# A change to a kernel

A Trainium2 kernel in raw Bass. Each change is traced through the code before it is run; then its result is given, and at the end why.

## The inputs

From the reference program:

~~~python
kernel_name = 'mk_prb_d1_jaxref_r4_b4c94a'
~~~

The reference program's inputs, by name, type and shape:

~~~text
L0_attn_x: float32 [4, 2048, 256]
L0_attn_Wq: float32 [256, 256]
L0_attn_bq: float32 [256]
L0_attn_Wk: float32 [256, 256]
L0_attn_bk: float32 [256]
L0_attn_Wv: float32 [256, 256]
L0_attn_bv: float32 [256]
L0_attn_Wp: float32 [256, 256]
L0_attn_bp: float32 [256]
L0_attn_bias_table: float32 [499, 16]
L0_attn_temperature: float32 [1]
L0_ffn_w1: float32 [1024, 256]
L0_ffn_b1: float32 [1024]
L0_ffn_w2: float32 [256, 1024]
L0_ffn_b2: float32 [256]
~~~

## The kernel

This version passes the check below. Parts that the changes do not touch are left out, as marked.

~~~python
from contextlib import ExitStack
import concourse.bass as bass
from concourse import mybir
ALU = mybir.AluOpType
ACT = mybir.ActivationFunctionType
# ... lines 6 to 11 stand in the diff
HDIM = EMB // HEADS
HIDDEN = 1024
TABLE = 499
EPS = 1e-5
KT = EMB // P
HT = HIDDEN // P
CHUNK = 512
TPC = CHUNK // P
CHUNKS = BATCH * TOKENS // CHUNK
CPB = TOKENS // CHUNK
NHEAD = BATCH * HEADS
QT = TOKENS // P
PARTS = 3
PAIRS = 6
SROWS = PAIRS * HDIM
MROWS = SROWS + PARTS
SLOTS = 3
VCOLS = 32
STEPS = QT
HALVES = 2
AHEAD = 4
FIRST_KEY = TOKENS - CHUNK
ORDER = "0m1m2v3"
WWIDE = CHUNK + 3 * P
# ... lines 36 to 41 stand in the diff
ALL_CHUNKS = QT * CPB
ALL_UNITS = QT * HALVES
ATT_STEP, PEAK_STEP = 3, STEPS - AHEAD + 2
ATT_AT, PEAK_AT = CPB * (ATT_STEP - 1), CPB * (PEAK_STEP - 1)
def place_of(chunk):
    return chunk + (chunk >= ATT_AT) + (chunk >= PEAK_AT)
ATT_PLACE, PEAK_PLACE, FIRST_PEAK_PLACE = ATT_AT, PEAK_AT + 1, -1 - CPB
# ... lines 49 to 54 stand in the diff
    engine.wait_ge(sem, value)
def build(nc, x, wq, bq, wk, bk, wv, bv, wp, bp, table, temperature, w1, b1, w2, b2, out):
    with ExitStack() as ctx:
        def sb(name, shape, dt=F32):
            return ctx.enter_context(nc.sbuf_tensor(name, shape, dt))
        def sem(name):
            return ctx.enter_context(nc.semaphore(name))
        parts_dram = nc.dram_tensor("parts_dram", [2, PARTS, BATCH * EMB, TOKENS], BF16).ap()
        base_dram = nc.dram_tensor("base_dram", [BATCH * TOKENS, EMB], F32).ap()
        delta_dram = nc.dram_tensor("delta_dram", [2, HEADS, DELTA], F32).ap()
        ident = sb("ident", [P, P])
        ident16 = sb("ident16", [P, P], BF16)
        scale = sb("scale", [P, 1])
        wproj = sb("wproj", [P, KT, EMB])
        vo = sb("vo", [P, NHEAD, QT, HDIM])
# ... lines 70 to 77 stand in the diff
        bq_col = sb("bq_col", [P, KT])
        bk_col = sb("bk_col", [P, KT])
# ... lines 80 to 87 stand in the diff
        std = sb("std", [P, TPC])
        rstd = sb("rstd", [P, TPC])
        eps_col = sb("eps_col", [P, 1])
# ... lines 91 to 98 stand in the diff
        base = sb("base", [P, TPC, EMB])
        stack_room = sb("stack_room", [P, 2, SLOTS, TOKENS], BF16)
        q_stack = stack_room[:, 0]
# ... lines 102 to 125 stand in the diff
        o_t = xt
        base_in = x_in
        ps = ctx.enter_context(nc.psum_tensor("ps", [P, 8, CHUNK], F32))
        w_loaded = sem("w_loaded")
        consts = sem("consts")
        ident_ok = sem("ident_ok")
        setup_step = sem("setup_step")
        signs_ok = sem("signs_ok")
        alpha2_turned = sem("alpha2_turned")
        sign_turned = sem("sign_turned")
        sign_copied = sem("sign_copied")
        table_turned = sem("table_turned")
        delta_ok = sem("delta_ok")
        delta_stored = sem("delta_stored")
        x_loaded = sem("x_loaded")
        ln_step = sem("ln_step")
        var_ok = sem("var_ok")
        std_ok = sem("std_ok")
        xn_ok = sem("xn_ok")
        xt_turned = sem("xt_turned")
# ... lines 146 to 151 stand in the diff
        h_taken = sem("h_taken")
        y_ready = sem("y_ready")
        y_taken = [sem("y_taken0"), sem("y_taken1")]
        split_step = sem("split_step")
        split_ok = sem("split_ok")
        base_step = sem("base_step")
        base_ok = sem("base_ok")
# ... lines 159 to 178 left out
        att_turned = sem("att_turned")
# ... lines 180 to 188 left out
        x_rows = x.rearrange("b (g t p) c -> p (b g) t c", t=TPC, p=P)
        out_rows = out.rearrange("b (g t p) c -> p (b g) t c", t=TPC, p=P)
        base_rows = base_dram.rearrange("(g t p) c -> p g t c", t=TPC, p=P)
        LOADS = 15
        TURNS = 2 * HT * KT
        block = ctx.enter_context(nc.Block())
        @block.sync
        def _(sp):
# ... lines 197 to 200 left out
            sp.dma_start(x_in[:, 0], x_rows[:, 0]).then_inc(x_loaded, 16)
            sp.dma_start(w1_raw, w1.rearrange("(t p) c -> p t c", p=P)).then_inc(w_loaded, 16)
            sp.dma_start(w2_raw, w2.rearrange("(t p) c -> p t c", p=P)).then_inc(w_loaded, 16)
            sp.dma_start(table_in[:, 0:3], table[0:3 * P, :].rearrange("(t p) h -> p t h", p=P)).then_inc(w_loaded, 16)
            sp.dma_start(table_in[0:TABLE - 3 * P, 3], table[3 * P:TABLE, :]).then_inc(w_loaded, 16)
            sp.dma_start(scale[:, :], row(temperature)).then_inc(w_loaded, 16)
            sp.dma_start(b1_col[:, :], b1.rearrange("(t p) -> p t", p=P),
                         allow_slow_non_contiguous=True).then_inc(w_loaded, 16)
            sp.dma_start(bq_col[:, :], bq.rearrange("(t p) -> p t", p=P),
                         allow_slow_non_contiguous=True).then_inc(w_loaded, 16)
            sp.dma_start(bk_col[:, :], bk.rearrange("(t p) -> p t", p=P),
                         allow_slow_non_contiguous=True).then_inc(w_loaded, 16)
            sp.dma_start(bv_row[:, :], row(bv)).then_inc(w_loaded, 16)
            sp.dma_start(b2_row[:, :], row(b2)).then_inc(w_loaded, 16)
            sp.dma_start(bp_row[:, :], row(bp)).then_inc(w_loaded, 16)
            sp.dma_start(wq_sb[:], weight(wq)).then_inc(w_loaded, 16)
            sp.dma_start(wk_sb[:], weight(wk)).then_inc(w_loaded, 16)
            sp.dma_start(wv_sb[:], weight(wv)).then_inc(w_loaded, 16)
            sp.dma_start(wproj[:], weight(wp)).then_inc(w_loaded, 16)
            sp.wait_ge(delta_ok, 1)
            sp.dma_start(delta_dram[0], delta).then_inc(delta_stored, 16)
# ... lines 222 to 228 stand in the diff
                for i in range(ITEMS):
                    sp.wait_ge(split_ok, ITEMS * c + i + 1)
                    dst = parts_dram[i // KT, :, bass.ds(rows + (i % KT) * P, P), bass.ds(cols, CHUNK)]
                    sp.dma_start(dst.rearrange("a r c -> r a c"), qk_part[:, i % 2]).then_inc(part_stored[i % 2], 16)
            def store_base(c):
# ... lines 234 to 246 stand in the diff
            sp.wait_ge(base_stored, 16 * CHUNKS)
            def load_stack(n):
                slot = n % SLOTS
                at_least(sp, stack_loaded, 16 * 12 * n)
                at = 0
                for a in range(PARTS):
                    k = PARTS - a
                    for j in range(k):
                        sp.dma_start(q_stack[at + j * HDIM:at + (j + 1) * HDIM, bass.ds(slot, 1), :],
                                     parts_dram[0, a, bass.ds(n * HDIM, HDIM), :]).then_inc(stack_loaded, 16)
                    for j in range(k):
                        sp.dma_start(k_stack[at + j * HDIM:at + (j + 1) * HDIM, bass.ds(slot, 1), :],
                                     parts_dram[1, j, bass.ds(n * HDIM, HDIM), :]).then_inc(stack_loaded, 16)
                    at += k * HDIM
            def toeplitz(which, n, width):
                r = delta_dram[which, bass.ds(n % HEADS, 1), 0:width]
                return bass.AP(tensor=r.tensor, offset=r.offset, ap=[[1, P], [1, width]])
            def load_bias_max(n):
                if not isinstance(n, int) or n > 0:
                    sp.wait_ge(unit_done, ALL_UNITS * (n - 1) + 4 * HALVES)
                sp.dma_start(bias_max[:, :], toeplitz(0, n, WWIDE)).then_inc(bias_max_loaded, 16)
            def load_bias_exp(n):
                at_least(sp, scores_biased, 4 * n)
                sp.dma_start(bias_exp[:, :], toeplitz(1, n, CHUNK)).then_inc(bias_exp_loaded, 16)
            def load_peak(n):
                sp.wait_ge(peak_copied, n + 1)
                dst = q_stack[SROWS:MROWS, bass.ds(n % SLOTS, 1), :].rearrange("a s (t p) -> a (s t) p", p=P)
                sp.dma_start(dst, peak_rows[:, :]).then_inc(peak_loaded, 16)
# ... lines 275 to 293 left out
            def load_base(g, j):
                sp.dma_start(base_in[:, j], base_rows[:, bass.ds(g, 1)]).then_inc(base_loaded[j], 16)
            def store_out(g, j):
                sp.wait_ge(out_ok, g + 1)
                sp.dma_start(out_rows[:, bass.ds(g, 1)], base_in[:, j]).then_inc(out_stored[j], 16)
            load_base(0, 0)
            load_base(1, 1)
            with sp.Fori(0, CHUNKS // 2 - 1) as r:
# ... lines 302 to 305 left out
            for j in range(2):
                store_out(CHUNKS - 2 + j, j)
            for j in range(2):
                sp.wait_ge(out_stored[j], 16 * (CHUNKS // 2))
        @block.tensor
        def _(pe):
            pe.wait_ge(ident_ok, 2)
            pe.wait_ge(w_loaded, 16 * LOADS)
            for t in range(4):
# ... lines 315 to 331 stand in the diff
                    at_least(pe, xt_ok, KT * c - KT + k + 1)
                    for t in range(TPC):
                        last = pe.transpose(ps[:, k, t * P:(t + 1) * P], xn[:, t, k * P:(k + 1) * P], ident[:, :])
# ... lines 335 to 397 stand in the diff
                first, final = (isinstance(n, int) and n == k for k in (0, NHEAD - 1))
                if before == ATT_PLACE and not first:
                    pe.wait_ge(att_ok, n)
                elif before == PEAK_PLACE and not final:
                    pe.wait_ge(peak_copied, n + 2)
                elif before == FIRST_PEAK_PLACE and first:
                    pe.wait_ge(peak_copied, 1)
                else:
                    if before in (ATT_PLACE, PEAK_PLACE):
                        before -= 3
                    if before >= -CPB:
                        pe.wait_ge(exp_done, ALL_CHUNKS * n + CPB + CHUNK_AT[before] + 1)
            def unit(n, s, half):
                if s == 0 and half == 0:
                    pe.wait_ge(stack_loaded, 16 * 12 * (n + 1))
                at_least(pe, unit_done, ALL_UNITS * n + HALVES * s + half - 1)
                for j in range(2):
                    at = (2 * half + j) * CHUNK
                    last = pe.matmul(ps[:, MAX_BANKS[half] + j, :],
                                     q_stack[0:SROWS, bass.ds(n % SLOTS, 1), s * P:(s + 1) * P],
                                     k_stack[0:SROWS, bass.ds(n % SLOTS, 1), at:at + CHUNK], start=True, stop=True)
# ... lines 419 to 424 left out
            def turn_att(n):
# ... lines 426 to 434 left out
                last.then_inc(att_turned, 1)
# ... lines 436 to 443 left out
            def times_v(n, kt):
                pe.wait_ge(exp_done, ALL_CHUNKS * n + CPB * (kt + 1))
# ... lines 446 to 491 left out
            def turn_o(g):
                pe.wait_ge(o_copied, g + 1)
                for k in range(KT):
                    at_least(pe, ot_ok[k], g)
                    for t in range(TPC):
                        last = pe.transpose(ps[:, k, t * P:(t + 1) * P], o_in[:, t, k * P:(k + 1) * P], ident[:, :])
                    last.then_inc(o_turned, 1)
            def project(g):
                for k in range(KT):
                    pe.wait_ge(ot_ok[k], g + 1)
                for j in range(2):
                    at_least(pe, out_ok, g)
                    for t in range(2):
                        for k in range(KT):
                            tile = 2 * j + t
                            last = pe.matmul(ps[:, 2 + j, t * EMB:(t + 1) * EMB], o_t[:, k, tile * P:(tile + 1) * P],
# ... lines 508 to 510 left out
            project(0)
            with pe.Fori(1, CHUNKS) as g:
                turn_o(g)
                project(g)
        @block.scalar
        def _(act):
            def turned_signs(b):
# ... lines 518 to 529 stand in the diff
            def take_xt(c):
                at_least(act, qkv_ready, 6 * c)
                at_least(act, xt_parts_ok, KT * c)
# ... lines 533 to 555 stand in the diff
                    act.wait_ge(scores_ready, ALL_CHUNKS * n + CPB * kt + c + 1)
                    if c == 0 and kt >= QT - 4:
                        act.wait_ge(scores_biased, 4 * n + kt - (QT - 4) + 1)
                    place = place_of(CPB * (kt - 1) + c)
                    act.activation(exps[:, kt % 2, c * CHUNK:(c + 1) * CHUNK], ps[:, bank_at(place), :],
# ... lines 561 to 567 stand in the diff
                at_least(act, peak_loaded, 16 * n)
                early = isinstance(n, int) and n == 0
                bank = bank_at(FIRST_PEAK_PLACE if early else PEAK_PLACE)
                act.activation(peak_rows[:, :], ps[:, bank, :].bitcast(BF16)[0:PARTS * QT, 0:P],
                               ACT.Copy).then_inc(peak_copied, 1)
            def head(n, first=False, ahead=True, more=True):
                for kt in range(1, STEPS + 1):
                    if kt == 1 and not first:
# ... lines 576 to 580 left out
                    elif more:
# ... lines 582 to 584 left out
            head(0, first=True)
            with act.Fori(1, NHEAD - 1) as n:
                head(n)
            head(NHEAD - 1, ahead=False, more=False)
            take_att(NHEAD - 1)
            act.wait_ge(att_ok, NHEAD)
            def copy_o(g):
                at_least(act, o_turned, KT * g)
                for t in range(TPC):
                    last = act.activation(o_in[:, t, :].rearrange("p (h d) -> p h d", h=HEADS),
                                          vo[:, bass.ds((g // CPB) * HEADS, HEADS),
                                             bass.ds((g % CPB) * TPC + t, 1), :].rearrange("p h o d -> p h (o d)"),
                                          ACT.Copy)
                last.then_inc(o_copied, 1)
            copy_o(0)
            with act.Fori(1, CHUNKS) as g:
                copy_o(g)
        @block.vector
        def _(dve):
            count = [0]
            def link(ins):
# ... lines 606 to 652 stand in the diff
                dve.wait_ge(ln_step, steps + TPC)
                dve.memset(wait_here[:, :], 0.0)
                for t in range(TPC):
                    last = dve.bn_aggr(moments[:, t, :], stats[:, t, :])
                last.then_inc(var_ok, 1)
                dve.wait_ge(std_ok, c + 1)
                dve.reciprocal(rstd[:, :], std[:, :]).then_inc(ln_step, 1)
                dve.wait_ge(ln_step, steps + TPC + 1)
                at_least(dve, xt_turned, KT * c)
                for t in range(TPC):
                    last = dve.tensor_scalar(xn[:, t, :], x_in[:, slot, t, :].rearrange("p a c -> p (a c)"),
                                             moments[:, t, 0:1], rstd[:, t:t + 1], ALU.subtract, ALU.mult)
                last.then_inc(xn_ok, 1)
# ... lines 666 to 724 stand in the diff
            def units(n, s):
                if s == 0:
                    at_least(dve, peak_ok, n)
                for half in range(HALVES):
                    dve.wait_ge(unit_ready, ALL_UNITS * n + HALVES * s + half + 1)
                    bank = MAX_BANKS[half]
                    if s < 4 and half == 1:
                        dve.tensor_reduce(peaks[:, s, 2:3], ps[:, bank, :], AX.X, ALU.max)
# ... lines 733 to 735 left out
                        top = P * s + CHUNK - 1
                        stop = top - CHUNK
                        rev = bias_max[:, top:(stop if stop >= 0 else None):-1]
                        src = ps[:, bank + 1, :]
                        dve.tensor_tensor_reduce(out=src, in0=src, in1=rev, scale=1.0, scalar=-3.0e38,
                                                 op0=ALU.add, op1=ALU.max,
                                                 accum_out=peaks[:, s, 3:4]).then_inc(unit_done, 1)
                    else:
                        dve.tensor_reduce(peaks[:, s, 2 * half:2 * half + 2], ps[:, bank:bank + 2, :],
                                          AX.X, ALU.max).then_inc(unit_done, 1)
            def take_max(n):
                dve.wait_ge(unit_done, ALL_UNITS * (n + 1))
                at_least(dve, peak_split, n)
                dve.tensor_reduce(peak[:, :], peaks[:, :, :], AX.X, ALU.max).then_inc(peak_ok, 1)
            def bias_scores(n, kt):
# ... lines 751 to 753 left out
                dve.wait_ge(scores_ready, ALL_CHUNKS * n + CPB * kt + 1)
                width = P * (t + 1)
                bank = bank_at(place_of(CPB * (kt - 1)))
                dve.tensor_tensor(ps[:, bank, 0:width], ps[:, bank, 0:width], bias_exp[:, width - 1::-1],
                                  ALU.add).then_inc(scores_biased, 1)
            def normalise(n):
                dve.wait_ge(att_turned, n + 1)
                att = ps[:, bank_at(ATT_PLACE), :].rearrange("p (t c d) -> p t c d", t=TPC, c=CPB)
                dve.reciprocal(rden[:, :, :], att[:, :, :, HDIM]).then_inc(rden_ok, 1)
                dve.wait_ge(rden_ok, n + 1)
                dst = vo[:, bass.ds(n, 1), :, :].rearrange("p n (c t) d -> p t (n c) d", t=TPC)
# ... lines 765 to 792 left out
            def sum_out(r):
                for i in range(2):
                    g = 2 * r + i
                    at_least(dve, proj_ready, 2 * g)
                    for k in range(KT):
                        dve.wait_ge(o_turned, KT * g + k + 1)
                        dve.tensor_copy(o_t[:, k, :], ps[:, k, :]).then_inc(ot_ok[k], 1)
                    dve.wait_ge(base_loaded[i], 16 * (r + 1))
                    for j in range(2):
                        dve.wait_ge(proj_ready, 2 * g + j + 1)
                        dst = base_in[:, i, 2 * j:2 * j + 2, :].rearrange("p t c -> p (t c)")
                        last = dve.tensor_tensor(dst, ps[:, 2 + j, :], dst, ALU.add)
                    last.then_inc(out_ok, 1)
            sum_out(0)
            with dve.Fori(1, CHUNKS // 2) as r:
                sum_out(r)
        @block.gpsimd
        def _(pool):
            def convert(out, in_):
                shape = list(in_.shape)
                zero = zeros[:, 0:1] if len(shape) == 2 else zeros[:, None, 0:1]
                return pool.tensor_tensor(out, in_, zero.to_broadcast(shape), ALU.add)
            for m in (ident, ident16):
                pool.memset(m[:, :], 0.0).then_inc(split_step, 1)
            pool.memset(peak_parts[:], 0.0).then_inc(ones_ok, 1)
            pool.memset(zeros[:, :], 0.0).then_inc(split_step, 1)
            pool.wait_ge(split_step, 3)
            for m in (ident, ident16):
                pool.affine_select(out=m[:, :], in_=m[:, :], compare_op=ALU.not_equal, fill=1.0, base=0,
# ... lines 822 to 830 stand in the diff
                pool.tensor_tensor(base[:], base[:], b2_row[:, None, :].to_broadcast([P, TPC, EMB]),
                                   ALU.add).then_inc(base_ok, 1)
            def split_qk(c):
                for i in range(ITEMS):
# ... lines 835 to 841 stand in the diff
                    pool.tensor_tensor(qk_rest[:, s, :], qk_val[:, s, :], qk_part[:, s, 0, :],
                                       ALU.subtract).then_inc(split_step, 1)
                    pool.wait_ge(split_step, done + 2)
                    convert(qk_part[:, s, 1, :], qk_rest[:, s, :]).then_inc(split_step, 1)
                    pool.wait_ge(split_step, done + 3)
                    pool.tensor_tensor(qk_part[:, s, 2, :], qk_rest[:, s, :], qk_part[:, s, 1, :],
# ... lines 848 to 855 stand in the diff
                rows = slice(8 * part, 8 * part + 8)
                convert(v_ones[:, rows, 0:HDIM],
                                 vo[:, bass.ds(n, 1), rows, :].rearrange("p n t d -> p (n t) d")).then_inc(v_copied, 1)
            def split_peak(n):
                pool.wait_ge(peak_ok, n + 1)
                at_least(pool, peak_turned, n)
                steps = 4 * n
                pool.tensor_tensor(neg_peak[:, 0, :], zeros[:, :], peak[:, :], ALU.subtract).then_inc(peak_step, 1)
# ... lines 864 to 866 left out
                pool.tensor_tensor(neg_peak[:, 1, :], neg_peak[:, 0, :], peak_parts[:, 0, :],
                                   ALU.subtract).then_inc(peak_step, 1)
# ... lines 869 to 871 left out
                pool.tensor_tensor(peak_parts[:, 2, :], neg_peak[:, 1, :], peak_parts[:, 1, :],
                                   ALU.subtract).then_inc(peak_split, 1)
            pool.wait_ge(qkv_taken, 6 * CHUNKS)
# ... lines 875 to 898 left out
~~~

## The check

Each version is built for the chip and then run in the instruction-level simulator with its race detector on. The run must end, and the outputs must be finite and agree with the reference within bounds. A version can fail by a data race, a semaphore race, a deadlock, NaN or inf, wrong values, a read of memory that it has not written, or a refusal by the build. The simulator fills memory that was never written with NaN and refuses most reads of bytes that still belong to an earlier tile.

## Change 1, to the kernel above

~~~diff
--- before.py
+++ after.py
@@ -6,6 +6,7 @@
 AX = mybir.AxisListType
 F32 = mybir.dt.float32
 BF16 = mybir.dt.bfloat16
+F16 = mybir.dt.float16
 P = 128
 BATCH, TOKENS, EMB = 4, 2048, 256
 HEADS = 16
@@ -36,6 +37,10 @@
 REV = CHUNK + P - 2
 DELTA = 1024
 ITEMS = 2 * KT
+LOW = 2.0 ** 11
+X_SLOTS = 3
+MADE = [("q", 0), ("q", 1), ("v", 0), ("v", 1), ("k", 0), ("k", 1)]
+SPLIT = [i for i, (what, _) in enumerate(MADE) if what != "v"]
 TURN_BANKS = (0, 1, 2)
 ATT_BANK = 3
 MAX_BANKS = (4, 6)
@@ -49,6 +54,9 @@
 CHUNK_AT = {place_of(c): c for c in range(-CPB, ALL_CHUNKS)}
 def bank_at(place):
     return TURN_BANKS[place % 3]
+def high_half(x):
+    v = x.bitcast(BF16)
+    return v[(slice(None),) * (len(v.shape) - 1) + (slice(1, None, 2),)]
 def at_least(engine, sem, value):
     if isinstance(value, int) and value <= 0:
         return
@@ -70,8 +78,9 @@
         wq_sb = sb("wq_sb", [P, KT, EMB])
         wk_sb = sb("wk_sb", [P, KT, EMB])
         wv_sb = sb("wv_sb", [P, KT, EMB])
-        sign1 = sb("sign1", [P, KT, HIDDEN], BF16)
-        sign2 = sb("sign2", [P, HT, EMB])
+        sign1 = sb("sign1", [P, KT, HIDDEN], F16)
+        sign1_low = sb("sign1_low", [P, KT, HIDDEN], F16)
+        sign2 = sb("sign2", [P, HT, EMB], BF16)
         alpha1 = sb("alpha1", [P, HT])
         alpha2 = sb("alpha2", [P, KT])
         alpha2_row = sb("alpha2_row", [P, EMB])
@@ -80,8 +89,7 @@
         b1_col = sb("b1_col", [P, HT])
         bv_row = sb("bv_row", [P, EMB])
         b2_row = sb("b2_row", [P, EMB])
-        bp_row = sb("bp_row", [P, EMB])
-        x_in = sb("x_in", [P, 2, TPC, EMB])
+        x_in = sb("x_in", [P, X_SLOTS, TPC, EMB])
         stats = sb("stats", [P, TPC, 6])
         wait_here = sb("wait_here", [P, 1])
         moments = sb("moments", [P, TPC, 2])
@@ -91,8 +99,10 @@
         xn = sb("xn", [P, TPC, EMB])
         xt = sb("xt", [P, KT, CHUNK])
         xt_rest = sb("xt_rest", [P, KT, CHUNK])
-        xt_parts = sb("xt_parts", [P, PARTS, KT, CHUNK], BF16)
+        xt_high = sb("xt_high", [P, KT, CHUNK], F16)
+        xt_low = sb("xt_low", [P, KT, CHUNK], F16)
         hid = sb("hid", [P, HT, CHUNK])
+        hid_low = sb("hid_low", [P, HT, CHUNK], BF16)
         qk_val = sb("qk_val", [P, 2, CHUNK])
         qk_rest = sb("qk_rest", [P, 2, CHUNK])
         qk_part = sb("qk_part", [P, 2, PARTS, CHUNK], BF16)
@@ -102,24 +112,27 @@
         k_stack = stack_room[:, 1]
         exps = sb("exps", [P, 2, TOKENS])
         v_ones = sb("v_ones", [P, QT, VCOLS])
-        bias_max = sb("bias_max", [P, WWIDE])
-        bias_exp = sb("bias_exp", [P, CHUNK])
+        bias_max = xn[:].rearrange("p t c -> p (t c)")[:, 0:WWIDE]
+        bias_exp = xt[:, 0]
         peaks = sb("peaks", [P, QT, CPB])
         peak = sb("peak", [P, QT])
         zeros = sb("zeros", [P, QT])
         neg_peak = sb("neg_peak", [P, 2, QT])
         peak_parts = sb("peak_parts", [P, P // QT, QT], BF16)
         peak_rows = sb("peak_rows", [PARTS * QT, P], BF16)
-        att_t = sb("att_t", [P, CHUNK])
+        att_t = xt_rest[:, 0]
         rden = sb("rden", [P, TPC, CPB])
+        hid_rest = exps[:].rearrange("p a (b c) -> p (a b) c", c=CHUNK)
+        room = stack_room[:].rearrange("p a s t -> p (a s t)").bitcast(F32)
         w1_raw = exps[:, 0].rearrange("p (t c) -> p t c", t=HT)
         w2_raw = exps[:, 1].rearrange("p (t c) -> p t c", t=KT)
         sgn_pos = hid[:, 0:4].rearrange("p a b -> p (a b)")
         sgn_neg = hid[:, 4:8].rearrange("p a b -> p (a b)")
-        table_in = qk_val[:, 0, 0:4 * HEADS].rearrange("p (t h) -> p t h", t=4)
-        table_t = xn[0:HEADS].rearrange("p a b -> p (a b)")
-        delta = xt_rest[0:HEADS].rearrange("p a b -> p (a b)")
-        delta_rev = qk_rest[0:HEADS].rearrange("p a b -> p (a b)")
+        table_in = room[:, 4 * DELTA:4 * DELTA + 4 * HEADS].rearrange("p (t h) -> p t h", t=4)
+        table_t = room[0:HEADS, 0:DELTA]
+        delta = room[0:HEADS, DELTA:2 * DELTA]
+        delta_rev = room[0:HEADS, 2 * DELTA:3 * DELTA]
+        bp_row = room[:, 5 * DELTA:5 * DELTA + EMB]
         diag = base[:, 0:KT, 0:P]
         all_ones = base[:, KT, 0:P]
         o_in = xn
@@ -146,6 +159,8 @@
         xt_ok = sem("xt_ok")
         xt_step = sem("xt_step")
         xt_parts_ok = sem("xt_parts_ok")
+        hid_step = sem("hid_step")
+        hid_parts_ok = sem("hid_parts_ok")
         qkv_ready = sem("qkv_ready")
         qkv_taken = sem("qkv_taken")
         h_ready = sem("h_ready")
@@ -222,7 +237,7 @@
             sp.dma_start(delta_dram[1], delta_rev).then_inc(delta_stored, 16)
             sp.wait_ge(delta_stored, 32)
             def load_x(c):
-                sp.dma_start(x_in[:, bass.ds(c % 2, 1)], x_rows[:, bass.ds(c, 1)]).then_inc(x_loaded, 16)
+                sp.dma_start(x_in[:, bass.ds(c % X_SLOTS, 1)], x_rows[:, bass.ds(c, 1)]).then_inc(x_loaded, 16)
             def store_parts(c):
                 rows = (c // CPB) * EMB
                 cols = (c % CPB) * CHUNK
@@ -234,13 +249,15 @@
                 sp.wait_ge(base_ok, c + 1)
                 sp.dma_start(base_rows[:, bass.ds(c, 1)], base[:]).then_inc(base_stored, 16)
             load_x(1)
+            load_x(2)
             store_parts(0)
-            with sp.Fori(1, CHUNKS - 1) as c:
+            with sp.Fori(1, CHUNKS - 2) as c:
+                store_parts(c)
                 store_base(c - 1)
-                load_x(c + 1)
+                load_x(c + 2)
+            for c in range(CHUNKS - 2, CHUNKS):
                 store_parts(c)
-            store_base(CHUNKS - 2)
-            store_parts(CHUNKS - 1)
+                store_base(c - 1)
             store_base(CHUNKS - 1)
             for i in range(2):
                 sp.wait_ge(part_stored[i], 16 * 2 * CHUNKS)
@@ -315,17 +332,6 @@
                 rows = P if t < 3 else TABLE - 3 * P
                 last = pe.transpose(ps[0:HEADS, 7, t * P:t * P + rows], table_in[0:rows, t, :], ident[0:rows, 0:rows])
             last.then_inc(table_turned, 1)
-            pe.wait_ge(alpha2_turned, 1)
-            for k in range(KT):
-                last = pe.matmul(ps[:, 6, k * P:(k + 1) * P], all_ones, diag[:, k], start=True, stop=True)
-            last.then_inc(alpha2_turned, 1)
-            pe.wait_ge(signs_ok, 1)
-            for b in range(TURNS):
-                if b >= 4:
-                    pe.wait_ge(sign_copied, b - 3)
-                second, t = divmod(b, TURNS // 2)
-                src = sgn_pos if not second else sgn_neg
-                pe.transpose(ps[:, b % 4, 0:P], src[:, t * P:(t + 1) * P], ident[:, :]).then_inc(sign_turned, 1)
             def turn_x(c):
                 pe.wait_ge(xn_ok, c + 1)
                 for k in range(KT):
@@ -335,63 +341,88 @@
                     last.then_inc(xt_turned, 1)
             def qkv(c):
                 pe.wait_ge(xt_ok, KT * (c + 1))
-                for i in range(ITEMS + 2):
+                for i, (what, j) in enumerate(MADE):
                     if i < 4:
                         at_least(pe, h_taken, HT * c - 4 + (i + 2) % 4 + 1)
                     else:
                         pe.wait_ge(qkv_taken, 6 * c + i - 3)
                     bank = 2 + i % 4
-                    if i < ITEMS:
-                        w = wq_sb if i < KT else wk_sb
+                    if what != "v":
+                        w = wq_sb if what == "q" else wk_sb
                         for k in range(KT):
-                            last = pe.matmul(ps[:, bank, :], w[:, k, (i % KT) * P:(i % KT + 1) * P], xt[:, k, :],
+                            last = pe.matmul(ps[:, bank, :], w[:, k, j * P:(j + 1) * P], xt[:, k, :],
                                              start=(k == 0), stop=(k == KT - 1))
                     else:
                         for t in range(2):
-                            tile = 2 * (i - ITEMS) + t
+                            tile = 2 * j + t
                             for k in range(KT):
                                 last = pe.matmul(ps[:, bank, t * EMB:(t + 1) * EMB], xt[:, k, tile * P:(tile + 1) * P],
                                                  wv_sb[:, k, :], start=(k == 0), stop=(k == KT - 1))
                     last.then_inc(qkv_ready, 1)
-            def hidden(c):
-                pe.wait_ge(xt_parts_ok, KT * (c + 1))
-                for m in range(HT):
-                    i = ITEMS + 2 + m
+            def hidden(c, tiles):
+                if tiles[0] == 0:
+                    pe.wait_ge(xt_parts_ok, KT * (c + 1))
+                for m in tiles:
+                    i = len(MADE) + m
                     if m < 4:
                         pe.wait_ge(qkv_taken, 6 * c + i - 3)
                     else:
                         pe.wait_ge(h_taken, HT * c + m - 3)
                     for k in range(KT):
-                        for a in range(PARTS):
-                            last = pe.matmul(ps[:, 2 + i % 4, :], sign1[:, k, m * P:(m + 1) * P], xt_parts[:, a, k, :],
-                                             start=(k == 0 and a == 0), stop=(k == KT - 1 and a == PARTS - 1))
+                        cols = slice(m * P, (m + 1) * P)
+                        pe.matmul(ps[:, 2 + i % 4, :], sign1[:, k, cols], xt_high[:, k, :],
+                                  start=(k == 0), stop=False)
+                        last = pe.matmul(ps[:, 2 + i % 4, :], sign1_low[:, k, cols], xt_low[:, k, :],
+                                         start=False, stop=(k == KT - 1))
                     last.then_inc(h_ready, 1)
             def ffn_out(c):
-                pe.wait_ge(h_taken, HT * (c + 1))
                 for j in range(2):
-                    at_least(pe, y_taken[j], c)
+                    pe.wait_ge(y_taken[j], c + 1)
                     for t in range(2):
                         tile = 2 * j + t
+                        cols = slice(tile * P, (tile + 1) * P)
                         for m in range(HT):
-                            last = pe.matmul(ps[:, 6 + j, t * EMB:(t + 1) * EMB], hid[:, m, tile * P:(tile + 1) * P],
-                                             sign2[:, m, :], start=(m == 0), stop=(m == HT - 1))
+                            if tile == 0:
+                                pe.wait_ge(hid_parts_ok, HT * c + m + 1)
+                            parts = (high_half(hid[:, m, cols]), high_half(hid_rest[:, m, cols]), hid_low[:, m, cols])
+                            for a, h in enumerate(parts):
+                                last = pe.matmul(ps[:, 6 + j, t * EMB:(t + 1) * EMB], h, sign2[:, m, :],
+                                                 start=(m == 0 and a == 0), stop=(m == HT - 1 and a == PARTS - 1))
                     last.then_inc(y_ready, 1)
+            turn_x(0)
+            pe.wait_ge(alpha2_turned, 1)
+            for k in range(KT):
+                last = pe.matmul(ps[:, 6, k * P:(k + 1) * P], all_ones, diag[:, k], start=True, stop=True)
+            last.then_inc(alpha2_turned, 1)
+            qkv(0)
+            pe.wait_ge(signs_ok, 1)
+            pe.wait_ge(y_taken[0], 1)
+            pe.wait_ge(y_taken[1], 1)
+            for b in range(TURNS):
+                if b >= 2:
+                    pe.wait_ge(sign_copied, b - 1)
+                second, t = divmod(b, TURNS // 2)
+                src = sgn_pos if not second else sgn_neg
+                pe.transpose(ps[:, 6 + b % 2, 0:P], src[:, t * P:(t + 1) * P], ident[:, :]).then_inc(sign_turned, 1)
             pe.wait_ge(sign_copied, TURNS)
-            pe.wait_ge(consts, 1)
-            turn_x(0)
-            qkv(0)
-            hidden(0)
+            first, second = range(HT // 2), range(HT // 2, HT)
+            hidden(0, first)
+            turn_x(1)
+            hidden(0, second)
             def chunk(c):
-                turn_x(c)
+                qkv(c)
                 ffn_out(c - 1)
-                qkv(c)
-                hidden(c)
-            chunk(1)
-            with pe.Fori(2, CHUNKS) as c:
+                hidden(c, first)
+                turn_x(c + 1)
+                hidden(c, second)
+            with pe.Fori(1, CHUNKS - 1) as c:
                 chunk(c)
+            qkv(CHUNKS - 1)
+            ffn_out(CHUNKS - 2)
+            hidden(CHUNKS - 1, range(HT))
             ffn_out(CHUNKS - 1)
             for j in range(2):
-                pe.wait_ge(y_taken[j], CHUNKS)
+                pe.wait_ge(y_taken[j], CHUNKS + 1)
             pe.wait_ge(ones_ok, 3)
             def bank_free(n, place):
                 before = place - 3
@@ -518,12 +549,12 @@
                 act.wait_ge(sign_turned, b + 1)
                 second, t = divmod(b, TURNS // 2)
                 if not second:
-                    dst = sign1[:, t % KT, (t // KT) * P:(t // KT + 1) * P]
+                    cols = slice((t // KT) * P, (t // KT + 1) * P)
+                    act.activation(sign1_low[:, t % KT, cols], ps[:, 6 + b % 2, 0:P], ACT.Copy, scale=1.0 / LOW)
+                    dst = sign1[:, t % KT, cols]
                 else:
                     dst = sign2[:, t % HT, (t // HT) * P:(t // HT + 1) * P]
-                act.activation(dst, ps[:, b % 4, 0:P], ACT.Copy).then_inc(sign_copied, 1)
-            for b in range(TURNS):
-                turned_signs(b)
+                act.activation(dst, ps[:, 6 + b % 2, 0:P], ACT.Copy).then_inc(sign_copied, 1)
             def root(c):
                 act.wait_ge(var_ok, c + 1)
                 act.activation(std[:, :], moments[:, :, 1], ACT.Sqrt, bias=eps_col[:, 0:1]).then_inc(std_ok, 1)
@@ -533,23 +564,26 @@
                 for k in range(KT):
                     act.wait_ge(xt_turned, KT * c + k + 1)
                     act.activation(xt[:, k, :], ps[:, k, :], ACT.Copy).then_inc(xt_ok, 1)
-            def gelus(c, more=True):
-                at_least(act, y_ready, 2 * c)
-                for m in range(HT):
+            def gelus(c, tiles):
+                if tiles[0] == 0:
+                    at_least(act, y_ready, 2 * c)
+                for m in tiles:
                     act.wait_ge(h_ready, HT * c + m + 1)
-                    act.activation(hid[:, m, :], ps[:, 2 + (ITEMS + 2 + m) % 4, :], ACT.Gelu,
+                    act.activation(hid[:, m, :], ps[:, 2 + (len(MADE) + m) % 4, :], ACT.Gelu,
                                    bias=b1_col[:, m:m + 1], scale=alpha1[:, m:m + 1]).then_inc(h_taken, 1)
-                    if m == 3 and more:
-                        root(c + 1)
-            act.wait_ge(consts, 1)
+            def chunk(c):
+                root(c + 1)
+                gelus(c, range(HT // 2))
+                take_xt(c + 1)
+                gelus(c, range(HT // 2, HT))
             root(0)
             take_xt(0)
-            gelus(0)
+            for b in range(TURNS):
+                turned_signs(b)
+            chunk(0)
             with act.Fori(1, CHUNKS - 1) as c:
-                take_xt(c)
-                gelus(c)
-            take_xt(CHUNKS - 1)
-            gelus(CHUNKS - 1, more=False)
+                chunk(c)
+            gelus(CHUNKS - 1, range(HT))
             def exp(n, kt):
                 at_least(act, pv_done, QT * n + kt - 1)
                 for c in range(CPB):
@@ -561,7 +595,6 @@
                                    ACT.Exp).then_inc(exp_done, 1)
             def take_att(n):
                 act.wait_ge(pv_done, QT * (n + 1))
-                at_least(act, att_turned, n)
                 act.activation(att_t[:, :], ps[:, ATT_BANK, :], ACT.Copy).then_inc(att_copied, 1)
             def take_peak(n):
                 act.wait_ge(peak_turned, n + 1)
@@ -606,47 +639,9 @@
                 count[0] += 1
                 ins.then_inc(setup_step, 1)
                 dve.wait_ge(setup_step, count[0])
-            dve.memset(eps_col[:, :], EPS)
-            dve.memset(all_ones, 1.0)
-            link(dve.memset(delta[:, :], 0.0))
-            link(dve.memset(delta_rev[:, :], 0.0))
-            dve.wait_ge(w_loaded, 16 * LOADS)
-            link(dve.tensor_scalar(scale[:, :], scale[:, :], 0.1, 10.0, ALU.max, ALU.min))
-            link(dve.tensor_scalar(scale[:, :], scale[:, :], float(EMB) ** 0.5, None, ALU.mult))
-            link(dve.reciprocal(scale[:, :], scale[:, :]))
-            for t in range(HT):
-                last = dve.scalar_tensor_tensor(out=hid[:, t, 0:EMB], in0=w1_raw[:, t, :], scalar=-1.0, in1=w1_raw[:, t, :],
-                                                op0=ALU.mult, op1=ALU.max)
-            link(last)
-            link(dve.tensor_reduce(alpha1[:, :], hid[:, :, 0:EMB], AX.X, ALU.add))
-            link(dve.tensor_scalar(alpha1[:, :], alpha1[:, :], 1.0 / EMB, None, ALU.mult))
-            link(dve.scalar_tensor_tensor(out=sgn_pos, in0=exps[:, 1], scalar=-1.0, in1=exps[:, 1],
-                                          op0=ALU.mult, op1=ALU.max))
-            link(dve.tensor_reduce(alpha2[:, :], sgn_pos.rearrange("p (t c) -> p t c", t=KT), AX.X, ALU.add))
-            link(dve.tensor_scalar(alpha2[:, :], alpha2[:, :], 1.0 / HIDDEN, None, ALU.mult))
-            dve.wait_ge(ident_ok, 2)
-            for k in range(KT):
-                last = dve.tensor_scalar(diag[:, k], ident[:, :], alpha2[:, k:k + 1], None, ALU.mult)
-            link(last)
-            dve.engine_nop().then_inc(alpha2_turned, 1)
-            for raw, dst in ((exps[:, 0], sgn_pos), (exps[:, 1], sgn_neg)):
-                link(dve.tensor_scalar(dst, raw, 0.0, None, ALU.is_gt))
-                link(dve.tensor_scalar(raw, raw, 0.0, None, ALU.is_lt))
-                link(dve.tensor_tensor(dst, dst, raw, ALU.subtract))
-            dve.engine_nop().then_inc(signs_ok, 1)
-            dve.wait_ge(table_turned, 1)
-            link(dve.tensor_copy(table_t[:, 0:TABLE], ps[0:HEADS, 7, 0:TABLE]))
-            link(dve.tensor_scalar(delta[:, 0:TABLE], table_t[:, 0:TABLE], table_t[:, TABLE - 1:TABLE],
-                                   scale[0:HEADS, 0:1], ALU.subtract, ALU.mult))
-            link(dve.tensor_copy(delta_rev[:, 0:REV + 1], delta[:, REV::-1]))
-            dve.engine_nop().then_inc(delta_ok, 1)
-            dve.wait_ge(alpha2_turned, 2)
-            link(dve.tensor_copy(alpha2_row[:, :], ps[:, 6, 0:EMB]))
-            link(dve.tensor_tensor(b2_row[:, :], b2_row[:, :], bp_row[:, :], ALU.add))
-            dve.engine_nop().then_inc(consts, 1)
             def layernorm(c, steps):
                 dve.wait_ge(x_loaded, 16 * (c + 1))
-                slot = bass.ds(c % 2, 1)
+                slot = bass.ds(c % X_SLOTS, 1)
                 for t in range(TPC):
                     last = dve.bn_stats(stats[:, t, :], x_in[:, slot, t, :].rearrange("p a c -> p (a c)"))
                     last.then_inc(ln_step, 1)
@@ -666,59 +661,105 @@
             LN_STEPS = TPC + 1
             def split_xt(c):
                 at_least(dve, h_ready, HT * c)
-                done = 3 * c
                 for k in range(KT):
+                    done = 2 * (KT * c + k)
                     dve.wait_ge(xt_ok, KT * c + k + 1)
-                    dve.tensor_copy(xt_parts[:, 0, k, :], xt[:, k, :]).then_inc(xt_step, 1)
-                    dve.wait_ge(xt_step, 3 * (KT * c + k) + 1)
-                    dve.tensor_tensor(xt_rest[:, k, :], xt[:, k, :], xt_parts[:, 0, k, :], ALU.subtract).then_inc(xt_step, 1)
-                    dve.wait_ge(xt_step, 3 * (KT * c + k) + 2)
-                    dve.tensor_copy(xt_parts[:, 1, k, :], xt_rest[:, k, :]).then_inc(xt_step, 1)
-                    dve.wait_ge(xt_step, 3 * (KT * c + k) + 3)
-                    dve.tensor_tensor(xt_parts[:, 2, k, :], xt_rest[:, k, :], xt_parts[:, 1, k, :],
-                                      ALU.subtract).then_inc(xt_parts_ok, 1)
+                    dve.tensor_copy(xt_high[:, k, :], xt[:, k, :]).then_inc(xt_step, 1)
+                    dve.wait_ge(xt_step, done + 1)
+                    dve.tensor_tensor(xt_rest[:, k, :], xt[:, k, :], xt_high[:, k, :], ALU.subtract).then_inc(xt_step, 1)
+                    dve.wait_ge(xt_step, done + 2)
+                    dve.tensor_scalar(xt_low[:, k, :], xt_rest[:, k, :], LOW, None, ALU.mult).then_inc(xt_parts_ok, 1)
             def take_qkv(c):
-                for i in range(ITEMS + 2):
+                for i, (what, j) in enumerate(MADE):
                     dve.wait_ge(qkv_ready, 6 * c + i + 1)
                     src = ps[:, 2 + i % 4, :]
-                    if i < ITEMS:
-                        at_least(dve, split_ok, ITEMS * c + i - 1)
-                        b = (bq_col if i < KT else bk_col)[:, i % KT:i % KT + 1]
-                        if i < KT:
-                            dve.tensor_scalar(qk_val[:, i % 2, :], src, b, scale[:, 0:1], ALU.add,
+                    if what != "v":
+                        at = SPLIT.index(i)
+                        s = at % 2
+                        at_least(dve, split_ok, ITEMS * c + at - 1)
+                        b = (bq_col if what == "q" else bk_col)[:, j:j + 1]
+                        if what == "q":
+                            dve.tensor_scalar(qk_val[:, s, :], src, b, scale[:, 0:1], ALU.add,
                                               ALU.mult).then_inc(qkv_taken, 1)
                         else:
-                            dve.tensor_scalar(qk_val[:, i % 2, :], src, b, None, ALU.add).then_inc(qkv_taken, 1)
+                            dve.tensor_scalar(qk_val[:, s, :], src, b, None, ALU.add).then_inc(qkv_taken, 1)
                     else:
                         for t in range(2):
-                            kt = (c % CPB) * TPC + 2 * (i - ITEMS) + t
+                            kt = (c % CPB) * TPC + 2 * j + t
                             last = dve.tensor_tensor(
                                 vo[:, bass.ds((c // CPB) * HEADS, HEADS), bass.ds(kt, 1), :].rearrange("p h o d -> p h (o d)"),
                                 src[:, t * EMB:(t + 1) * EMB].rearrange("p (h d) -> p h d", h=HEADS),
                                 bv_row[:, :].rearrange("p (h d) -> p h d", h=HEADS), ALU.add)
                         last.then_inc(qkv_taken, 1)
+            def split_hid(c):
+                for m in range(HT):
+                    dve.wait_ge(h_taken, HT * c + m + 1)
+                    dve.tensor_tensor(hid_rest[:, m, :], hid[:, m, :], high_half(hid[:, m, :]),
+                                      ALU.subtract).then_inc(hid_step, 1)
+                    if m % 2:
+                        dve.wait_ge(hid_step, HT * c + m + 1)
+                        for k in (m - 1, m):
+                            dve.tensor_tensor(hid_low[:, k, :], hid_rest[:, k, :], high_half(hid_rest[:, k, :]),
+                                              ALU.subtract).then_inc(hid_parts_ok, 1)
             def take_y(c):
                 at_least(dve, base_stored, 16 * c)
                 for j in range(2):
                     dve.wait_ge(y_ready, 2 * c + j + 1)
                     dve.tensor_tensor(base[:, 2 * j:2 * j + 2, :], ps[:, 6 + j, :].rearrange("p (t c) -> p t c", t=2),
                                       alpha2_row[:, None, :].to_broadcast([P, 2, EMB]), ALU.mult).then_inc(y_taken[j], 1)
-            dve.wait_ge(delta_stored, 32)
+            dve.memset(all_ones, 1.0)
+            dve.memset(delta[:, :], 0.0)
+            dve.memset(delta_rev[:, :], 0.0)
+            link(dve.memset(eps_col[:, :], EPS))
             layernorm(0, 0)
+            dve.wait_ge(w_loaded, 16 * LOADS)
+            link(dve.tensor_scalar(scale[:, :], scale[:, :], 0.1, 10.0, ALU.max, ALU.min))
+            link(dve.tensor_scalar(scale[:, :], scale[:, :], float(EMB) ** 0.5, None, ALU.mult))
+            link(dve.reciprocal(scale[:, :], scale[:, :]))
+            link(dve.scalar_tensor_tensor(out=sgn_pos, in0=exps[:, 1], scalar=-1.0, in1=exps[:, 1],
+                                          op0=ALU.mult, op1=ALU.max))
+            link(dve.tensor_reduce(alpha2[:, :], sgn_pos.rearrange("p (t c) -> p t c", t=KT), AX.X, ALU.add))
+            link(dve.tensor_scalar(alpha2[:, :], alpha2[:, :], 1.0 / HIDDEN, None, ALU.mult))
+            dve.wait_ge(ident_ok, 2)
+            for k in range(KT):
+                last = dve.tensor_scalar(diag[:, k], ident[:, :], alpha2[:, k:k + 1], None, ALU.mult)
+            last.then_inc(alpha2_turned, 1)
+            link(dve.scalar_tensor_tensor(out=sgn_neg, in0=exps[:, 0], scalar=-1.0, in1=exps[:, 0],
+                                          op0=ALU.mult, op1=ALU.max))
+            link(dve.tensor_reduce(alpha1[:, :], sgn_neg.rearrange("p (t c) -> p t c", t=HT), AX.X, ALU.add))
+            link(dve.tensor_scalar(alpha1[:, :], alpha1[:, :], 1.0 / EMB, None, ALU.mult))
+            for raw, dst in ((exps[:, 0], sgn_pos), (exps[:, 1], sgn_neg)):
+                link(dve.tensor_scalar(dst, raw, 0.0, None, ALU.is_gt))
+                link(dve.tensor_scalar(raw, raw, 0.0, None, ALU.is_lt))
+                last = dve.tensor_tensor(dst, dst, raw, ALU.subtract)
+            last.then_inc(signs_ok, 1)
+            dve.wait_ge(table_turned, 1)
+            dve.tensor_copy(table_t[:, 0:TABLE], ps[0:HEADS, 7, 0:TABLE]).then_inc(y_taken[1], 1)
+            dve.wait_ge(y_taken[1], 1)
+            link(dve.tensor_scalar(delta[:, 0:TABLE], table_t[:, 0:TABLE], table_t[:, TABLE - 1:TABLE],
+                                   scale[0:HEADS, 0:1], ALU.subtract, ALU.mult))
+            dve.tensor_copy(delta_rev[:, 0:REV + 1], delta[:, REV::-1]).then_inc(delta_ok, 1)
+            dve.wait_ge(alpha2_turned, 2)
+            dve.tensor_copy(alpha2_row[:, :], ps[:, 6, 0:EMB]).then_inc(y_taken[0], 1)
+            dve.tensor_tensor(b2_row[:, :], b2_row[:, :], bp_row[:, :], ALU.add).then_inc(consts, 1)
             split_xt(0)
             take_qkv(0)
             layernorm(1, LN_STEPS)
+            dve.wait_ge(sign_turned, TURNS)
+            split_hid(0)
+            split_xt(1)
             def chunk(c):
-                split_xt(c)
-                take_y(c - 1)
                 take_qkv(c)
                 layernorm(c + 1, LN_STEPS * (c + 1))
+                take_y(c - 1)
+                split_hid(c)
+                split_xt(c + 1)
             chunk(1)
             with dve.Fori(2, CHUNKS - 1) as c:
                 chunk(c)
-            split_xt(CHUNKS - 1)
+            take_qkv(CHUNKS - 1)
             take_y(CHUNKS - 2)
-            take_qkv(CHUNKS - 1)
+            split_hid(CHUNKS - 1)
             take_y(CHUNKS - 1)
             dve.memset(v_ones[:, :, HDIM:VCOLS], 1.0).then_inc(ones_ok, 1)
             dve.memset(k_stack[SROWS:MROWS, :, :], 1.0).then_inc(ones_ok, 1)
@@ -822,9 +863,9 @@
                                    pattern=[[-1, P]], channel_multiplier=1).then_inc(ident_ok, 1)
             pool.wait_ge(consts, 1)
             def add_base(c):
-                slot = bass.ds(c % 2, 1)
+                slot = bass.ds(c % X_SLOTS, 1)
                 for j in range(2):
-                    pool.wait_ge(y_taken[j], c + 1)
+                    pool.wait_ge(y_taken[j], c + 2)
                 pool.tensor_tensor(base[:], base[:], x_in[:, slot].rearrange("p a t c -> p (a t) c"),
                                    ALU.add).then_inc(base_step, 1)
                 pool.wait_ge(base_step, c + 1)
@@ -835,7 +876,7 @@
                     at = ITEMS * c + i
                     s = i % 2
                     done = 3 + 3 * at
-                    pool.wait_ge(qkv_taken, 6 * c + i + 1)
+                    pool.wait_ge(qkv_taken, 6 * c + SPLIT[i] + 1)
                     at_least(pool, part_stored[s], 16 * (2 * c + i // 2))
                     convert(qk_part[:, s, 0, :], qk_val[:, s, :]).then_inc(split_step, 1)
                     pool.wait_ge(split_step, done + 1)
@@ -848,8 +889,8 @@
                                        ALU.subtract).then_inc(split_ok, 1)
             split_qk(0)
             with pool.Fori(1, CHUNKS) as c:
+                split_qk(c)
                 add_base(c - 1)
-                split_qk(c)
             add_base(CHUNKS - 1)
             def copy_v(n, part):
                 at_least(pool, pv_done, QT * n - (8 if part == 0 else 0))
~~~

### Trace

1. The hunks in order.
- F16, LOW, X_SLOTS=3, MADE, SPLIT=[0,1,4,5] and `high_half` are added.
- `sign1` becomes F16, `sign1_low` is new, `sign2` becomes BF16; `x_in` has 3 slots; `xt_high`/`xt_low` replace `xt_parts`; `hid_low` is new.
- `bias_max`→xn, `bias_exp`→xt, `att_t`→xt_rest, `hid_rest`→exps; `table_in`, `table_t`, `delta`, `delta_rev`, `bp_row`→stack_room.
- Semaphores `hid_step` and `hid_parts_ok` are new.
- sp: `load_x(2)` goes early and the stores are reordered.
- PE: signs go to banks 6/7, qkv order is q,v,k, hidden is halved, ffn_out has three parts.
- ACT: signs after `take_xt(0)`, chunk reordered, `at_least(act, att_turned, n)` removed.
- DVE: setup after `layernorm(0)`, `split_hid` added, y_taken starts one higher.
- Pool: x slots mod 3, y_taken c+2, SPLIT offsets, add_base after split_qk.

2. Space. Growth is sign1_low 4096, x_in 4096, hid_low 8192. Savings are sign2 4096, bp_row 1024, xt parts 2048, bias_max 3584, bias_exp 2048, att_t 2048. Net +1536 B. The printed large buffers come to about 206,000 B (vo 65536, stack 24576, hid and exps 32768, x_in 12288, and so on). The Trainium skill's SBUF page gives about 208 KiB, 212,992 B, so some 6 KiB or more remains.

3. `room` is 2·3·2048 bf16 = 6144 fp32. table_t is 0..1023, delta 1024..2047, delta_rev 2048..3071, table_in 4096..4159, bp_row 5120..5375: disjoint and in range. DVE reads bp_row after `w_loaded` 240. `load_stack` overwrites the room only after `sp.wait_ge(base_stored, 16 * CHUNKS)`, and sp itself waited `delta_stored` 32. The k_stack memset is later on DVE, after DVE's bp_row read and after PE's table_in read (`table_turned`). Closed.

4. Are the other aliases still live when overwritten? bias_max and bias_exp load after that same base_stored wait, which follows base_ok, y_taken, y_ready and thereby every PE read of xn and xt. copy_o writes xn after `att_ok` NHEAD, after DVE's last bias read. hid_rest in exps is first written after DVE's own last raw sign read; exp writes exps after scores_ready, which PE issues after `ffn_out`. All ordered.

5. Start-up deadlock? PE runs the table turn, `turn_x(0)`, `alpha2_turned` 1, the alpha2 matmul (value 2), `qkv(0)`, then `signs_ok`, y_taken[0], y_taken[1]. DVE runs `layernorm(0)`, which needs ACT `root(0)` (ACT's first work); it then raises alpha2_turned, signs_ok, y_taken[1], waits alpha2_turned 2, raises y_taken[0] and consts, then does `split_xt(0)` and `take_qkv(0)`. PE i=4 needs qkv_taken 1, i=5 needs 2. DVE k0 needs split_ok 1, from Pool after consts and qkv_taken 1. ACT signs follow `take_xt(0)`. No cycle.

6. Banks 6/7. Sign b=0 takes bank 6 after y_taken[0]≥1 (alpha2 copy done); b=1 takes bank 7 after y_taken[1]≥1 (table copy done). For b≥2, `wait_ge(sign_copied, b - 1)` covers copy b−2. `ffn_out(0)` follows sign_copied TURNS. ffn_out(c) waits c+1, add_base c+2, the tail CHUNKS+1: consistent with the extra increment.

7. Banks 2..5. qkv uses 2,3,4,5,2,3; hidden m=0..3 uses 4,5,2,3 with qkv_taken 6c+3..6c+6, the last takers of those banks. m=4 waits h_taken 8c+1. At c=1, i=0 waits h_taken 7 (m=6, bank 2), i=1 waits 8, i=2 waits 5 (m=4, bank 4). Correct.

8. Middle trip c. PE `qkv(c)` has xt_ok from ACT's previous chunk. DVE takes it, runs `layernorm(c+1)`, met by ACT `root(c+1)` at its chunk start; xn is free since turn_x(c) is done. Then ffn_out(c−1) has hid_parts_ok 8c from the previous DVE trip, and `take_y(c-1)` needs base_stored 16(c−1): sp store_base(c−2) follows Pool add_base(c−2), fed by take_y(c−2). gelus(c) waits y_ready 2c, which also protects hid, hid_rest and hid_low. `take_xt(c+1)` waits qkv_ready 6(c+1) and xt_parts_ok 2(c+1). `split_xt(c+1)` waits h_ready 8(c+1). No cycle.

9. Last trips. sp's loop runs c=1..CHUNKS−3, loading 3..CHUNKS−1; then store_parts and store_base(c−1) for the last two, then the final base. PE's and ACT's loops end at CHUNKS−2, DVE's likewise. Slot (c+2)%3=(c−1)%3 is refilled after base_ok c, when Pool has read it and the layernorm long preceded.

10. `x_loaded`: load_x(0) is confirmed by DVE before delta_ok, hence before loads 1 and 2. Those two are issued back to back, and `layernorm(1)` waits 32. Could load 2's increments fill load 1's count? The Trainium skill's DMA page says partial increments of two in-flight transfers on one semaphore can satisfy a wait early. Before the change, there was likewise no `x_loaded` wait between loads 0 and 1 when DVE waited for 16, and that version passed the detector. This does not prove safety, since the exposure is now a plain pair. Both loads come from one sp queue, and DVE reaches the wait only after alpha2 work and `take_qkv(0)`, so the data will have landed in the run. It stays an open risk.

11. Numerics. sign1_low=±2^-11 is exact in F16, and xt_low=rest·2^11 restores the remainder. hid's odd bf16 half, hid_rest's odd half and hid_low carry 8 bits each and match bf16 `sign2`. `high_half` of 128 fp32 gives 256 bf16 and takes 128 by step 2. PE operand dtypes match pairwise, and start/stop flags cover the groups. ACT and DVE write 16-bit only to SBUF.

12. split_hid: hid_low for (m−1,m) waits hid_step 8c+m+1; PE waits hid_parts_ok 8c+m+1 before each m of tile 0, and later tiles follow. alpha1 is ordered to ACT through signs_ok and sign_turned; b1_col through w_loaded.

13. Removed att_turned wait: `take_att(n)` waits pv_done QT·(n+1), which PE raises after head n's products. turn_att(n−1)'s place lies in left-out lines; ATT_STEP 3 puts it early in head n, before that, and the Trainium skill says matmuls complete in order.

14. No certain fault follows. The riskiest new access is layernorm(1)'s read of slot 1 behind `x_loaded` 32 with two loads outstanding; its wait line and the single sp queue are what hold it. A semaphore race there is the main alternative; the forecast is a pass.

Verdict before the run: it passes the check (chance of passing: 70 in 100).

### Result

The version failed with a semaphore race.

~~~text
SemaphoreRace: DVE (I-3951) waits for semaphore $111 x_loaded >= 32, which can be met by SP (I-72) (incremented it to 32) and also by SP (I-73) (incremented it to 48): on hardware the wait may pass after either.
~~~

## Trying a fix

Step 10 found this fault: I-72 is `load_x(1)`, I-73 `load_x(2)`, and either can meet `layernorm(1)`'s `x_loaded` 32. Load 2 must follow load 1's completion, so sp has to wait for 32 between them. Later loads already follow `layernorm(c + 1)` through `base_ok`.

~~~diff
--- before.py
+++ after.py
@@ -250,4 +250,5 @@
                 sp.dma_start(base_rows[:, bass.ds(c, 1)], base[:]).then_inc(base_stored, 16)
             load_x(1)
+            sp.wait_ge(x_loaded, 32)
             load_x(2)
             store_parts(0)
~~~

Load 2 now starts after loads 0 and 1 have given their 32, so its increments are ordered after those that DVE counts. The new wait needs only two issued loads, so it cannot deadlock, and no count or space changes. `load_x(c + 2)` in the loop follows `take_y(c - 1)`, itself after `layernorm(c + 1)`. A second fault hidden by the first, among the aliases or left-out lines, is the remaining risk. Chance of passing: 84 in 100.

The patched version passed the check.

The run confirms that ordering load 2 behind load 1 removes the race, and no second fault showed; the patched version was not run on a chip. The added `sp.wait_ge(x_loaded, 32)` cures the fault. It gives up only the overlap of loads 1 and 2 and holds `store_parts(0)` until load 1 has landed. The third slot and the two-ahead loads in the loop stay.

## Why change 1 failed

An increment that a wait does not count is safe when it is ordered after that wait or after the counted increments; here load 2's was ordered after neither. The Trainium skill's DMA page adds that completion is not FIFO per issuing engine and reports stale reads from shared counts on trn2, so `bn_stats` could read slot 1 early. Before the change, `store_base(0)` held load 2 back. This kernel on a chip: not run.

The trace in hindsight. Step 10 found the right pair and asked the right question, but left it as only "an open risk" on the strength of "Both loads come from one sp queue" and "the data will have landed in the run". Neither is an ordering: the DMA page that the step cites denies completion order per issuing engine, and DVE's late arrival at the wait is only timing.

The step also leaned on loads 0 and 1 of the kernel before the change. Its printed lines show no `x_loaded` wait between them, and why the checker accepted that is not shown, so it clears nothing. The pairs are not alike either: there sp passed `sp.wait_ge(delta_ok, 1)` and `sp.wait_ge(delta_stored, 32)` between loads 0 and 1, while after the change no wait stands between loads 1 and 2. For loads from 2 on, that kernel's `load_x(c + 1)` followed `store_base(c - 1)`, so DVE had already passed the previous wait. The change removed that spacing for load 2, and the patched version supplies an order in its place.

Step 14 repeats the error by naming the queue as part of what holds the read. The byte totals for the net growth in step 2 recount correctly.

To carry over. When a change deepens a prefetch so that two DMAs incrementing one semaphore are issued together and the consumer waits for the first's count alone, check that the second issue is ordered after the first's full count or after the consumer's wait for that count, or give each its own semaphore; a shared queue or a late consumer does not order them.
